# A change to a kernel

A Trainium2 kernel in Tile for eight cores. Each change is traced through the code before it is run; then its result is given, and at the end why.

## The inputs

From the reference program:

~~~python
kernel_name = 'mk_xattn_seq_d1_seqx_r2_3674f1'
~~~

The reference program's inputs, by name, type and shape, before any split over the cores:

~~~text
x: bfloat16 [16, 256, 2048]
ctx_4096: bfloat16 [16, 256, 2048]
mask_Bx1x4096_ff1: bfloat16 [16, 1, 2048]
L0_xattn_W_in: bfloat16 [768, 256]
L0_xattn_b_in: bfloat16 [768]
L0_xattn_W_out: bfloat16 [256, 256]
L0_xattn_b_out: bfloat16 [256]
~~~

## The kernel

This version passes the check below.

~~~python
import numpy as np
import concourse.bass as bass
import concourse.tile as tile
from concourse import libnrt, mybir
BF = mybir.dt.bfloat16
F32 = mybir.dt.float32
ACTF = mybir.ActivationFunctionType
ALU = mybir.AluOpType
PSUM = bass.MemoryType.PSUM
POOL, SP = mybir.EngineType.Pool, mybir.EngineType.SP
STEPS = 8
TOK = 512
C = 256
SCALE = 1.0 / float(np.sqrt(32.0))
EPS = 1e-5
def input_shard_spec():
    act = ("core_a", None, ("core_b", "hbm"))
    return {"x": act, "ctx_4096": act, "mask_Bx1x4096_ff1": act}
def _routes():
    arms = [libnrt.ArmIdentity(k, n=128) for k in range(128)]
    return {a.logical: a.pa for a in arms}
def kernel(tc, ins, outs):
    nc = tc.nc
    x, ctx, msk = ins["x"], ins["ctx_4096"], ins["mask_Bx1x4096_ff1"]
    w_in, b_in = ins["L0_xattn_W_in"], ins["L0_xattn_b_in"]
    w_out, b_out = ins["L0_xattn_W_out"], ins["L0_xattn_b_out"]
    out = outs[0]
    pa_of = _routes()
    eye = np.eye(128, dtype=np.float32)
    sel = np.zeros((8, 32, 4), np.float32)
    for r in range(8):
        for q in range(4):
            for s in range(4):
                sel[r, (r // 4 * 4 + q) * 4 + s, s] = 1.0 / 2048.0
    eye_d = nc.inline_tensor(eye, name="eye_const")
    sel_d = nc.inline_tensor(sel, name="sel_const")
    from contextlib import ExitStack
    with ExitStack() as es:
        def pool(name, bufs, **k):
            return es.enter_context(tc.tile_pool(name=name, bufs=bufs, **k))
        cst = pool("cst", 1)
        big = pool("big", 1)
        wk = pool("wk", 2)
        ps_s = pool("ps_s", 2, space=PSUM)
        ps_p = pool("ps_p", 4, space=PSUM)
        ra = [big.tile([128, 2, 4, TOK], BF, name=f"ra{p}") for p in range(STEPS)]
        rb = [big.tile([128, 2, 4, TOK], BF, name=f"rb{p}") for p in range(STEPS)]
        gat = [cst.tile([32, 128], F32, name=f"gat{p}") for p in range(STEPS)]
        cc = es.enter_context(tc.collective(
            replica_groups=[list(range(8))],
            shared_outs=[t[:] for t in ra] + [t[:] for t in rb] + [t[:] for t in gat],
            sems=2 * STEPS,
        ))
        es.enter_context(tc.manual_schedule(engines={mybir.EngineType.PE, mybir.EngineType.Activation, mybir.EngineType.DVE, POOL, SP}))
        win = cst.tile([128, 6, C], BF, name="win")
        wout = cst.tile([128, 2, C], BF, name="wout")
        idf = cst.tile([128, 128], F32, name="idf")
        bt = cst.tile([6, 128], BF, name="bt")
        mrow = cst.tile([32, 128], BF, name="mrow")
        mqr = cst.tile([32, 2, 64], BF, name="mqr")
        mrhs = cst.tile([128, STEPS, TOK], BF, name="mrhs")
        brow = cst.tile([128, C], BF, name="brow")
        bor = cst.tile([33, C], BF, name="bor")
        nc.gpsimd.memset(mrhs[:], 0.0)
        nc.gpsimd.memset(brow[:], 0.0)
        selt = cst.tile([32, 4], F32, name="selt")
        ctall = big.tile([128, STEPS, 2, TOK], BF, name="ctall")
        xall = big.tile([128, STEPS, 2, TOK], BF, name="xall")
        ct = [ctall[:, p] for p in range(STEPS)]
        xt = [xall[:, p] for p in range(STEPS)]
        def load(eng, dst, src, p):
            eng.dma_start(out=dst[p], in_=src[p].rearrange("(k p) t -> p k t", p=128))
        mq_src = msk.rearrange("b o (jj jp c q) -> c (b o jj) jp q", jj=2, jp=2, c=2, q=64)
        nc.sync.dma_start(out=win[:, 0:4], in_=w_in[0:512].rearrange("(m p) c -> p m c", p=128))
        nc.scalar.dma_start(out=idf[:], in_=eye_d[:, :])
        load(nc.sync, ct, ctx, 0)
        nc.scalar.dma_start(out=win[:, 4:6], in_=w_in[512:768].rearrange("(m p) c -> p m c", p=128))
        nc.sync.dma_start(out=bt[0:6, :], in_=b_in.rearrange("(m p) -> m p", p=128))
        nc.sync.dma_start(out=mrow[:], in_=msk.rearrange("b o (j t) -> (b o j) t", t=128))
        for c2 in range(2):
            nc.sync.dma_start(out=mqr[c2 * 16:(c2 + 1) * 16], in_=mq_src[c2])
        nc.sync.dma_start(out=wout[:], in_=w_out.rearrange("(m p) c -> p m c", p=128))
        pid = nc.sync.partition_id()
        load(nc.sync, ct, ctx, 1)
        for r in (0, 32):
            nc.scalar.dma_start(out=bor[r:r + 1, :], in_=b_out.rearrange("(o c) -> o c", o=1))
            nc.scalar.dma_start(out=mrhs[r:r + 1], in_=msk.rearrange("b o t -> o b t"))
        load(nc.sync, xt, x, 0)
        load(nc.sync, ct, ctx, 2)
        load(nc.sync, xt, x, 1)
        nc.sync.dma_start(out=selt[:], in_=sel_d[bass.ds(pid, 1)].rearrange("o r s -> (o r) s"))
        load(nc.sync, ct, ctx, 3)
        load(nc.sync, xt, x, 2)
        for p in range(4, STEPS):
            load(nc.sync, ct, ctx, p)
            load(nc.sync, xt, x, p - 1)
        load(nc.sync, xt, x, STEPS - 1)
        idb = cst.tile([128, 128], BF, name="idb")
        nc.vector.tensor_copy(idb[:], idf[:])
        mh = cst.tile([128, 2], F32, name="mh")
        nc.gpsimd.memset(mh[:], -0.5)
        wT = cst.tile([128, 2, 768], BF, name="wT")
        woT = cst.tile([128, 2, C], BF, name="woT")
        for g in range(2):
            for kt in range(2):
                n = 4 if g == 0 else 2
                t = ps_p.tile([128, 2, 512], BF, name="tw", tag="p")
                for m in range(n):
                    nc.tensor.transpose(t[:, 0, m * 128:(m + 1) * 128], win[:, g * 4 + m, kt * 128:(kt + 1) * 128], idb[:])
                eng = nc.vector.tensor_copy if kt == 0 else nc.scalar.copy
                eng(wT[:, kt, g * 512:g * 512 + n * 128], t[:, 0, 0:n * 128])
        bcol_ps = ps_p.tile([128, 6], BF, name="bcolp", tag="p")
        nc.tensor.transpose(bcol_ps[:], bt[:], idb[0:6, 0:6])
        bcol = cst.tile([128, 6], F32, name="bcol")
        bvb = cst.tile([128, 2, 33], BF, name="bvb")
        nc.vector.tensor_copy(bcol[:], bcol_ps[:])
        nc.vector.tensor_copy(bvb[:], bcol_ps[:, 4:6].unsqueeze(2).broadcast_to([128, 2, 33]))
        m01 = cst.tile([32, 2, 64], F32, name="m01")
        anyk = cst.tile([32, 2], F32, name="anyk")
        meff = cst.tile([32, 2, 64], BF, name="meff")
        mk = cst.tile([128, STEPS, 4], F32, name="mk")
        mq = cst.tile([128, 2, STEPS, 2], F32, name="mq")
        bfull = cst.tile([33, C], F32, name="bfull")
        bhi = cst.tile([33, C], BF, name="bhi")
        def masks():
            nc.vector.tensor_scalar(out=m01[:], in0=mrow[:].rearrange("r (c k) -> r c k", c=2), scalar1=0.0, scalar2=None, op0=ALU.is_gt)
            nc.vector.tensor_reduce(out=anyk[:], in_=m01[:], axis=mybir.AxisListType.X, op=ALU.max)
            nc.vector.tensor_scalar(out=anyk[:], in0=anyk[:], scalar1=-1.0, scalar2=1.0, op0=ALU.mult, op1=ALU.add)
            nc.vector.tensor_tensor(out=meff[:], in0=m01[:], in1=anyk[:].unsqueeze(2).broadcast_to([32, 2, 64]), op=ALU.max)
            mk_ps = ps_p.tile([128, 64], BF, name="mkp", tag="p")
            nc.tensor.transpose(mk_ps[:, 0:32], meff[:].rearrange("r c k -> r (c k)"), idb[0:32, 0:32])
            nc.tensor.transpose(mk_ps[:, 32:64], mqr[:].rearrange("r c k -> r (c k)"), idb[0:32, 0:32])
            nc.vector.tensor_copy(mk[:].rearrange("p a b -> p (a b)"), mk_ps[:, 0:32])
            nc.vector.tensor_copy(mq[:].rearrange("p a b c -> p (a b c)"), mk_ps[:, 32:64])
        def outweights():
            t = ps_p.tile([128, 2, 512], BF, name="two", tag="p")
            for kt in range(2):
                for m in range(2):
                    nc.tensor.transpose(t[:, kt, m * 128:(m + 1) * 128], wout[:, m, kt * 128:(kt + 1) * 128], idb[:])
            nc.vector.tensor_copy(woT[:], t[:, :, 0:C])
            b2_ps = ps_p.tile([33, C], F32, name="b2p", tag="p")
            for kt in range(2):
                nc.tensor.matmul(b2_ps[:], bvb[:, kt], woT[:, kt], start=(kt == 0), stop=(kt == 1))
            for r in (0, 32):
                nc.vector.tensor_tensor(out=bfull[r:r + 1], in0=b2_ps[r:r + 1], in1=bor[r:r + 1], op=ALU.add)
            nc.vector.tensor_copy(brow[0:1], bfull[0:1])
            nc.vector.tensor_copy(bhi[32:33], bfull[32:33])
            nc.vector.tensor_tensor(out=brow[32:33], in0=bfull[32:33], in1=bhi[32:33], op=ALU.subtract)
        Q, K, V, A, U, ATT, ST, MV, RS = ({} for _ in range(9))
        rc = cst.tile([128, STEPS, 2, 2, 8], F32, name="rc")
        def vones(p):
            V[p] = wk.tile([128, 4, 8, 33], BF, name="v")
            nc.gpsimd.tensor_copy(V[p][:, :, :, 32:33], mk[:, p].unsqueeze(2).unsqueeze(3).broadcast_to([128, 4, 8, 1]))
        def qproj(p):
            Q[p] = wk.tile([128, 2, TOK], BF, name="q", bufs=1)
            ps = ps_s.tile([128, 2, TOK], F32, name="qp", tag="s")
            for m in range(2):
                for kt in range(2):
                    nc.tensor.matmul(ps[:, m], wT[:, kt, m * 128:(m + 1) * 128], ct[p][:, kt], start=(kt == 0), stop=(kt == 1), skip_group_check=True)
                nc.vector.tensor_scalar(out=Q[p][:, m], in0=ps[:, m], scalar1=bcol[:, m:m + 1], scalar2=None, op0=ALU.add)
        def kproj(p):
            K[p] = wk.tile([128, 2, TOK], BF, name="k", bufs=1)
            ps = ps_s.tile([128, 2, TOK], F32, name="kp", tag="s")
            for m in range(2):
                for kt in range(2):
                    nc.tensor.matmul(ps[:, m], wT[:, kt, (m + 2) * 128:(m + 3) * 128], ct[p][:, kt], start=(kt == 0), stop=(kt == 1), skip_group_check=True)
                (nc.scalar.copy if m == 0 else nc.vector.tensor_copy)(K[p][:, m], ps[:, m])
        def vproj(p, jj):
            ps = ps_p.tile([128, 2, C], F32, name="vp", tag="p")
            for jp in range(2):
                j = jj * 2 + jp
                for kt in range(2):
                    nc.tensor.matmul(ps[:, jp], ct[p][:, kt, j * 128:(j + 1) * 128], wT[:, kt, 512:768], start=(kt == 0), stop=(kt == 1), skip_group_check=True)
            for jp in range(2):
                j = jj * 2 + jp
                nc.scalar.activation(V[p][:, j, :, 0:32], ps[:, jp].rearrange("p (h d) -> p h d", h=8), ACTF.Copy, scale=mk[:, p, j:j + 1])
        def scores(p):
            s = [ps_s.tile([128, 2, 4, 2, 64], F32, name="sc", tag="s") for _ in range(2)]
            A[p] = [wk.tile([128, 2, 4, 2, 64], BF, name=f"a{rr}") for rr in range(2)]
            q, k = Q[p], K[p]
            for j in range(4):
                for hf in range(2):
                    for c2 in range(2):
                        for r in range(4):
                            tk = slice((2 * j + c2) * 64, (2 * j + c2 + 1) * 64)
                            nc.tensor.matmul(s[r // 2][c2 * 64:(c2 + 1) * 64, r % 2, j, hf], k[32 * r:32 * r + 32, hf, tk], q[32 * r:32 * r + 32, hf, tk],
                                             start=True, stop=True, skip_group_check=True)
            for rr in range(2):
                nc.scalar.activation(A[p][rr][:], s[rr][:], ACTF.Exp, scale=SCALE)
        def values(p):
            a, v = A[p], V[p]
            U[p] = [[ps_p.tile([128, 8, 33], F32, name="u", tag="p") for c2 in range(2)] for jj in range(2)]
            for jj in range(2):
                for h in range(8):
                    for jp in range(2):
                        for c2 in range(2):
                            j = jj * 2 + jp
                            nc.tensor.matmul(U[p][jj][c2][jp * 64:(jp + 1) * 64, h], a[h % 4 // 2][c2 * 64:(c2 + 1) * 64, h % 2, j, h // 4],
                                             v[c2 * 64:(c2 + 1) * 64, j, h], start=True, stop=True, skip_group_check=True)
        def weigh(p):
            rm = wk.tile([128, 2, 2, 8], F32, name="rm")
            att = ATT[p] = wk.tile([128, 2, 2, 8, 32], BF, name="att", bufs=1)
            for jj in range(2):
                for c2 in range(2):
                    nc.vector.reciprocal(rc[:, p, jj, c2].unsqueeze(2), U[p][jj][c2][:, :, 32:33])
            nc.vector.tensor_tensor(out=rm[:], in0=rc[:, p], in1=mq[:, :, p].rearrange("p c j -> p j c").unsqueeze(3).broadcast_to([128, 2, 2, 8]), op=ALU.mult)
            for jj in range(2):
                for c2 in range(2):
                    nc.vector.tensor_tensor(out=att[:, jj, c2], in0=U[p][jj][c2][:, :, 0:32], in1=rm[:, jj, c2].unsqueeze(2).broadcast_to([128, 8, 32]), op=ALU.mult)
        def turn(p):
            tp = ps_p.tile([128, 2, 512], BF, name="tp", tag="p")
            for jj in range(2):
                for c2 in range(2):
                    for ch in range(2):
                        tv = tp[:, ch, jj * 256:(jj + 1) * 256].rearrange("p (j c q) -> p c j q", j=2, c=2)
                        nc.tensor.transpose(tv[:, c2], ATT[p][:, jj, c2].rearrange("p h d -> p (h d)")[:, ch * 128:(ch + 1) * 128], idb[:])
                nc.scalar.copy(ct[p][:, :, jj * 256:(jj + 1) * 256], tp[:, :, jj * 256:(jj + 1) * 256])
        def outproj(p):
            ST[p] = wk.tile([128, 4], F32, name="st")
            for m in range(2):
                ps = ps_p.tile([128, TOK], F32, name="op", tag="p")
                for kt in range(2):
                    nc.tensor.matmul(ps[:], woT[:, kt, m * 128:(m + 1) * 128], ct[p][:, kt], start=(kt == 0), stop=False)
                nc.tensor.matmul(ps[:], brow[:, m * 128:(m + 1) * 128], mrhs[:, p], start=False, stop=True)
                nc.vector.scalar_tensor_tensor(out=ra[p][:, m, 0], in0=ps[:], scalar=0.0, in1=xt[p][:, m], op0=ALU.add, op1=ALU.add, accum_out=ST[p][:, m:m + 1])
        def squares(p):
            for m in range(2):
                junk = wk.tile([128, TOK], BF, name="junk", bufs=1)
                nc.scalar.activation(junk[:], ra[p][:, m, 0], ACTF.Square, accum_out=ST[p][:, 2 + m:3 + m])
        def sums(p):
            stp = ps_p.tile([4, 128], F32, name="stp", tag="p")
            nc.tensor.transpose(stp[:], ST[p][:], idf[:])
            sts = wk.tile([4, 128], F32, name="sts")
            nc.vector.tensor_copy(sts[:], stp[:])
            inc = cc.remote_dma_broadcast_einops(gat[p][:], sts[:], remote_sem=cc.sems[p], repeat="R p f -> S (R p) f")
            return inc
        def moments(p, inc):
            cc.wait_inc(cc.sems[p], inc, acquire=[gat[p][:]])
            tot = ps_p.tile([128, 4], F32, name="tot", tag="p")
            nc.tensor.matmul(tot[:], gat[p][:], selt[:], start=True, stop=True)
            mv = MV[p] = wk.tile([128, 4], F32, name="mv")
            nc.vector.tensor_copy(mv[:], tot[:])
            m2 = wk.tile([128, 2], F32, name="m2")
            nc.vector.tensor_tensor(out=m2[:], in0=mv[:, 0:2], in1=mv[:, 0:2], op=ALU.mult)
            var = wk.tile([128, 2], F32, name="var")
            nc.vector.scalar_tensor_tensor(out=var[:], in0=mv[:, 2:4], scalar=EPS, in1=m2[:], op0=ALU.add, op1=ALU.subtract)
            rs = RS[p] = wk.tile([128, 2], F32, name="rs")
            nc.gpsimd.tensor_tensor(out=rs[:], in0=var[:], in1=mh[:], op=ALU.pow)
        def norm(p):
            for m in range(2):
                nc.vector.tensor_scalar(out=ra[p][:, m, 0], in0=ra[p][:, m, 0], scalar1=MV[p][:, m:m + 1], scalar2=RS[p][:, m:m + 1], op0=ALU.subtract, op1=ALU.mult)
        ov = out.rearrange("n (h c) (r t) -> n c h r t", h=2, r=4)
        def ship(p):
            for arm in tc.SwitchCoreId([POOL, SP], n=128):
                rank = arm.logical % 8
                if rank:
                    to = pa_of[arm.logical - rank]
                    dst = ra[p][:, :, rank] if rank < 4 else rb[p][:, :, rank - 4]
                    for h in range(2):
                        cc.remote_dma(dst[:, h], ra[p][:, h, 0], remote_sem=cc.sems[STEPS + p], pid=to.pnc, routing_id=to.rid,
                                      dma_engine_mask=libnrt.get_dma_mask_from_physical(arm.pa.phys, to.phys))
                else:
                    n_inc = 2 * sum(bin(libnrt.get_dma_mask_from_physical(pa_of[arm.logical + r].phys, arm.pa.phys)).count("1") for r in range(1, 8))
                    cc.wait_inc(cc.sems[STEPS + p], n_inc, acquire=[ra[p][:], rb[p][:]])
                    nc.sync.dma_start(out=ov[p], in_=ra[p][:])
                    nc.sync.dma_start(out=ov[8 + p], in_=rb[p][:])
        INC = {}
        N = STEPS
        qproj(0)
        kproj(0)
        masks()
        vones(0)
        vproj(0, 0)
        vproj(0, 1)
        scores(0)
        outweights()
        for i in range(N + 2):
            if i + 1 < N:
                vones(i + 1)
            if i >= 2:
                moments(i - 2, INC[i - 2])
            if 1 <= i <= N:
                outproj(i - 1)
                squares(i - 1)
            if i >= 2:
                norm(i - 2)
            if i + 1 < N:
                qproj(i + 1)
                kproj(i + 1)
            if 1 <= i <= N:
                INC[i - 1] = sums(i - 1)
            if i < N:
                values(i)
                weigh(i)
            if i >= 2:
                ship(i - 2)
            if i + 1 < N:
                vproj(i + 1, 0)
                vproj(i + 1, 1)
            if i < N:
                turn(i)
            if i + 1 < N:
                scores(i + 1)
~~~

## The check

Each version is built for the chip and then run in the instruction-level simulator with its race detector on. The run must end, and the outputs must be finite and agree with the reference within bounds. A version can fail by a data race, a semaphore race, a deadlock, NaN or inf, wrong values, a read of memory that it has not written, or a refusal by the build. The simulator fills memory that was never written with NaN and refuses most reads of bytes that still belong to an earlier tile. Tile gives a tile its slot at its first write; tiles of one tag take their slots in the order in which the code first writes them, while other ready work may be reordered; a deadlock over slots is found when the kernel is built. The race detector takes semaphore waits and drains, with what follows from them, as order. Queue order serves between TensorE's matmuls and transposes, except in the row-tile case below; on another engine it does not order a compute instruction's write after an earlier compute instruction's read, whatever the distance. It also counts as data races, when nothing orders them, two engines on one PSUM bank and 32-partition quadrant, reads included; two matmuls from different row tiles of one tiling mode into one bank and quadrant; and two Pool instructions in which different Q7 cores both read or both write the same 16 partitions, the cores being counted from each operand's start partition. A wait on an engine's compute instruction covers its earlier compute instructions. Most reads of SBUF or PSUM bytes last written under another tensor's name are refused, padding included.

## Change 1, to the kernel above

~~~diff
--- before.py
+++ after.py
@@ -41,7 +41,7 @@
         cst = pool("cst", 1)
         big = pool("big", 1)
         wk = pool("wk", 2)
-        ps_s = pool("ps_s", 2, space=PSUM)
+        ps_s = pool("ps_s", 4, space=PSUM)
         ps_p = pool("ps_p", 4, space=PSUM)
         ra = [big.tile([128, 2, 4, TOK], BF, name=f"ra{p}") for p in range(STEPS)]
         rb = [big.tile([128, 2, 4, TOK], BF, name=f"rb{p}") for p in range(STEPS)]
@@ -151,41 +151,43 @@
         def vones(p):
             V[p] = wk.tile([128, 4, 8, 33], BF, name="v")
             nc.gpsimd.tensor_copy(V[p][:, :, :, 32:33], mk[:, p].unsqueeze(2).unsqueeze(3).broadcast_to([128, 4, 8, 1]))
+        def proj(p, m):
+            ps = ps_s.tile([128, TOK], F32, name="qk", tag="s")
+            for kt in range(2):
+                nc.tensor.matmul(ps[:], wT[:, kt, m * 128:(m + 1) * 128], ct[p][:, kt], start=(kt == 0), stop=(kt == 1))
+            return ps
         def qproj(p):
             Q[p] = wk.tile([128, 2, TOK], BF, name="q", bufs=1)
-            ps = ps_s.tile([128, 2, TOK], F32, name="qp", tag="s")
+            ps = [proj(p, m) for m in range(2)]
             for m in range(2):
-                for kt in range(2):
-                    nc.tensor.matmul(ps[:, m], wT[:, kt, m * 128:(m + 1) * 128], ct[p][:, kt], start=(kt == 0), stop=(kt == 1), skip_group_check=True)
-                nc.vector.tensor_scalar(out=Q[p][:, m], in0=ps[:, m], scalar1=bcol[:, m:m + 1], scalar2=None, op0=ALU.add)
+                nc.vector.tensor_scalar(out=Q[p][:, m], in0=ps[m][:], scalar1=bcol[:, m:m + 1], scalar2=None, op0=ALU.add)
         def kproj(p):
             K[p] = wk.tile([128, 2, TOK], BF, name="k", bufs=1)
-            ps = ps_s.tile([128, 2, TOK], F32, name="kp", tag="s")
-            for m in range(2):
-                for kt in range(2):
-                    nc.tensor.matmul(ps[:, m], wT[:, kt, (m + 2) * 128:(m + 3) * 128], ct[p][:, kt], start=(kt == 0), stop=(kt == 1), skip_group_check=True)
-                (nc.scalar.copy if m == 0 else nc.vector.tensor_copy)(K[p][:, m], ps[:, m])
-        def vproj(p, jj):
-            ps = ps_p.tile([128, 2, C], F32, name="vp", tag="p")
-            for jp in range(2):
-                j = jj * 2 + jp
-                for kt in range(2):
-                    nc.tensor.matmul(ps[:, jp], ct[p][:, kt, j * 128:(j + 1) * 128], wT[:, kt, 512:768], start=(kt == 0), stop=(kt == 1), skip_group_check=True)
-            for jp in range(2):
-                j = jj * 2 + jp
-                nc.scalar.activation(V[p][:, j, :, 0:32], ps[:, jp].rearrange("p (h d) -> p h d", h=8), ACTF.Copy, scale=mk[:, p, j:j + 1])
+            ps = [proj(p, m + 2) for m in range(2)]
+            nc.scalar.copy(K[p][:, 0], ps[0][:])
+            nc.vector.tensor_copy(K[p][:, 1], ps[1][:])
+        def vproj(p):
+            for jj in range(2):
+                ps = ps_s.tile([128, 2, C], F32, name="vp", tag="s")
+                for jp in range(2):
+                    j = jj * 2 + jp
+                    for kt in range(2):
+                        nc.tensor.matmul(ps[:, jp], ct[p][:, kt, j * 128:(j + 1) * 128], wT[:, kt, 512:768], start=(kt == 0), stop=(kt == 1), skip_group_check=True)
+                for jp in range(2):
+                    j = jj * 2 + jp
+                    nc.scalar.activation(V[p][:, j, :, 0:32], ps[:, jp].rearrange("p (h d) -> p h d", h=8), ACTF.Copy, scale=mk[:, p, j:j + 1])
         def scores(p):
-            s = [ps_s.tile([128, 2, 4, 2, 64], F32, name="sc", tag="s") for _ in range(2)]
-            A[p] = [wk.tile([128, 2, 4, 2, 64], BF, name=f"a{rr}") for rr in range(2)]
+            s = [ps_s.tile([128, 4, 2, 64], F32, name="sc", tag="s") for _ in range(4)]
+            A[p] = [wk.tile([128, 4, 2, 64], BF, name=f"a{rr}") for rr in range(4)]
             q, k = Q[p], K[p]
             for j in range(4):
                 for hf in range(2):
                     for c2 in range(2):
                         for r in range(4):
                             tk = slice((2 * j + c2) * 64, (2 * j + c2 + 1) * 64)
-                            nc.tensor.matmul(s[r // 2][c2 * 64:(c2 + 1) * 64, r % 2, j, hf], k[32 * r:32 * r + 32, hf, tk], q[32 * r:32 * r + 32, hf, tk],
+                            nc.tensor.matmul(s[r][c2 * 64:(c2 + 1) * 64, j, hf], k[32 * r:32 * r + 32, hf, tk], q[32 * r:32 * r + 32, hf, tk],
                                              start=True, stop=True, skip_group_check=True)
-            for rr in range(2):
+            for rr in range(4):
                 nc.scalar.activation(A[p][rr][:], s[rr][:], ACTF.Exp, scale=SCALE)
         def values(p):
             a, v = A[p], V[p]
@@ -195,26 +197,27 @@
                     for jp in range(2):
                         for c2 in range(2):
                             j = jj * 2 + jp
-                            nc.tensor.matmul(U[p][jj][c2][jp * 64:(jp + 1) * 64, h], a[h % 4 // 2][c2 * 64:(c2 + 1) * 64, h % 2, j, h // 4],
+                            nc.tensor.matmul(U[p][jj][c2][jp * 64:(jp + 1) * 64, h], a[h % 4][c2 * 64:(c2 + 1) * 64, j, h // 4],
                                              v[c2 * 64:(c2 + 1) * 64, j, h], start=True, stop=True, skip_group_check=True)
         def weigh(p):
             rm = wk.tile([128, 2, 2, 8], F32, name="rm")
-            att = ATT[p] = wk.tile([128, 2, 2, 8, 32], BF, name="att", bufs=1)
+            ATT[p] = [[wk.tile([128, 8, 32], BF, name=f"att{jj}{c2}", bufs=1) for c2 in range(2)] for jj in range(2)]
             for jj in range(2):
                 for c2 in range(2):
                     nc.vector.reciprocal(rc[:, p, jj, c2].unsqueeze(2), U[p][jj][c2][:, :, 32:33])
             nc.vector.tensor_tensor(out=rm[:], in0=rc[:, p], in1=mq[:, :, p].rearrange("p c j -> p j c").unsqueeze(3).broadcast_to([128, 2, 2, 8]), op=ALU.mult)
             for jj in range(2):
                 for c2 in range(2):
-                    nc.vector.tensor_tensor(out=att[:, jj, c2], in0=U[p][jj][c2][:, :, 0:32], in1=rm[:, jj, c2].unsqueeze(2).broadcast_to([128, 8, 32]), op=ALU.mult)
+                    nc.vector.tensor_tensor(out=ATT[p][jj][c2][:], in0=U[p][jj][c2][:, :, 0:32], in1=rm[:, jj, c2].unsqueeze(2).broadcast_to([128, 8, 32]), op=ALU.mult)
         def turn(p):
-            tp = ps_p.tile([128, 2, 512], BF, name="tp", tag="p")
+            tp = [ps_p.tile([128, 2, 256], BF, name="tp", tag="p") for _ in range(2)]
             for jj in range(2):
                 for c2 in range(2):
                     for ch in range(2):
-                        tv = tp[:, ch, jj * 256:(jj + 1) * 256].rearrange("p (j c q) -> p c j q", j=2, c=2)
-                        nc.tensor.transpose(tv[:, c2], ATT[p][:, jj, c2].rearrange("p h d -> p (h d)")[:, ch * 128:(ch + 1) * 128], idb[:])
-                nc.scalar.copy(ct[p][:, :, jj * 256:(jj + 1) * 256], tp[:, :, jj * 256:(jj + 1) * 256])
+                        tv = tp[jj][:, ch].rearrange("p (j c q) -> p c j q", j=2, c=2)
+                        nc.tensor.transpose(tv[:, c2], ATT[p][jj][c2][:].rearrange("p h d -> p (h d)")[:, ch * 128:(ch + 1) * 128], idb[:])
+            for jj in range(2):
+                nc.scalar.copy(ct[p][:, :, jj * 256:(jj + 1) * 256], tp[jj][:])
         def outproj(p):
             ST[p] = wk.tile([128, 4], F32, name="st")
             for m in range(2):
@@ -270,33 +273,33 @@
         kproj(0)
         masks()
         vones(0)
-        vproj(0, 0)
-        vproj(0, 1)
+        vproj(0)
         scores(0)
         outweights()
         for i in range(N + 2):
             if i + 1 < N:
                 vones(i + 1)
+            if 1 <= i <= N:
+                outproj(i - 1)
             if i >= 2:
                 moments(i - 2, INC[i - 2])
             if 1 <= i <= N:
-                outproj(i - 1)
                 squares(i - 1)
-            if i >= 2:
-                norm(i - 2)
             if i + 1 < N:
                 qproj(i + 1)
                 kproj(i + 1)
+            if i < N:
+                values(i)
             if 1 <= i <= N:
                 INC[i - 1] = sums(i - 1)
+            if i >= 2:
+                norm(i - 2)
             if i < N:
-                values(i)
                 weigh(i)
             if i >= 2:
                 ship(i - 2)
             if i + 1 < N:
-                vproj(i + 1, 0)
-                vproj(i + 1, 1)
+                vproj(i + 1)
             if i < N:
                 turn(i)
             if i + 1 < N:
~~~

### Trace

1. The diff in order.
- `ps_s` goes from 2 to 4 buffers; tag "s" tiles shrink from 4 KiB to 2 KiB.
- New `proj` gives one [128, 512] F32 tile per `m`; `qproj` and `kproj` each take two and evacuate after both.
- `vproj(p)` merges both halves and moves from tag "p" to tag "s".
- `scores` uses four `s` tiles and four `A` tiles instead of two; `values` indexes `a[h % 4]`.
- `weigh` splits `att` into four tiles; `turn` uses two `tp` tiles of tag "p", and both copies follow all transposes.
- In the loop, `outproj(i-1)` precedes `moments(i-2)`; `values(i)` precedes `sums(i-1)`; `norm(i-2)` follows `sums(i-1)`; `weigh(i)` stays after them.

2. PSUM space. Before: tag "s" was 2 × 2 banks and tag "p" 4 × 1, making 8. Now the largest "s" tile is 512 × 4 = 2048 bytes, one bank, so 4 + 4 = 8 banks. The eight banks of 2 KiB are filled exactly.

3. `proj`. `ps[:]` is one bank; `start=(kt == 0), stop=(kt == 1)` is one accumulation group over it. In `kproj`, `proj(p, m + 2)` selects `wT` columns 256 to 512, the same as `(m + 2) * 128` before. Bias column `bcol[:, m:m+1]` is unchanged. Two groups never share a bank here.

4. Do the four "s" slots block? Iteration 0: `qproj(1)` 2, `kproj(1)` 2, `vproj(1)` 2, `scores(1)` 4. `scores(0)` filled all four, and its four Exp activations on ScalarE come before everything in the loop. Each projection tile is read by DVE or ScalarE right after its matmuls, and `vproj`'s by the activations inside `jj`. For `scores(1)`, slots are freed by `kproj`'s two copies and the `vproj` activations, all earlier in the code. No reader sits behind a later claimant. Closed.

5. Scores and row tiles. `s[r][c2 * 64:(c2 + 1) * 64, j, hf]` is written only by row group `r`; each of the four tiles has its own bank. Before, `r % 2` was a stride of 4 × 2 × 64 × 4 = 2048 bytes, also a bank. The two `c2` values use different column halves. Thus matmuls from different row tiles do not meet in a bank, which is the condition the Trainium skill's PSUM page sets. `A[p][rr]` holds 512 bf16 per partition; `a[h % 4]` with `[.., j, h // 4]` matches `r = h % 4`, `hf = h // 4`. Bytes: 4 × 1 KiB × 2 buffers, equal to 2 × 2 KiB × 2. Closed.

6. `weigh` and `turn`. Each `att{jj}{c2}` is 8 × 32 × 2 = 512 bytes; four make the old 2 KiB. Each is fully written before `turn` reads it. `tp[jj][:, ch]` has 256 columns, split as j=2, c=2, q=64, and `tv[:, c2]` receives 128 columns in even runs starting on 4-byte boundaries. The copy into `ct[p][:, :, jj*256:(jj+1)*256]` has shape [128, 2, 256] on both sides. Two banks, two tiles; no sharing with the ScalarE read. Closed.

7. Moved `outproj`/`moments`. `outproj(i-1)` reads `ct[i-1]` from `turn(i-1)` of the previous iteration, and writes `ST[i-1]` before `squares`. `tot` of tag "p" comes after two "op" tiles whose DVE readers precede. `norm(i-2)` has `MV` and `RS` from `moments`, and still precedes `ship(i-2)`. Data is right. Closed.

8. Moved `values` before `sums`: do four "p" slots suffice? At i = 1 the code first runs `values(1)`:
`U[p] = [[ps_p.tile([128, 8, 33], F32, name="u", tag="p") for c2 in range(2)] for jj in range(2)]`
Each is 8 × 33 × 4 = 1056 bytes, padded to a bank. Four tiles take all four slots. Their only readers are in `weigh(1)`: the reciprocals and the multiplies into `ATT[p][jj][c2]`.
Next is `sums(0)`: `stp = ps_p.tile([4, 128], F32, name="stp", tag="p")`, first written by `nc.tensor.transpose(stp[:], ST[p][:], idf[:])`. This is the fifth tile of tag "p", so the transpose waits for `U[1][0][0]` to be released, that is for the DVE multiply of `weigh(1)`.

9. Can that release come? DVE code order at i = 1 is: `outproj(0)`, `qproj(2)`, `kproj(2)`, then `nc.vector.tensor_copy(sts[:], stp[:])` of `sums(0)`, then `weigh(1)`. The copy needs the transpose; the transpose needs the multiply of `weigh(1)`; that multiply stands behind the copy on DVE. If DVE keeps code order, this is a cycle: PE transpose → DVE copy → DVE `weigh` → slot → PE transpose.

10. Does DVE keep code order? `tc.manual_schedule(engines={... PE, Activation, DVE, POOL, SP})` names DVE and every other engine used, and the loop's interleaving is written by hand. If ready work could pass, `weigh(1)` depends on nothing in `sums(0)`, and DVE could run it first, which breaks the cycle. The call's name and its full engine list favour fixed order.

11. Did the old order have the cycle? There `sums(i-1)` came before `values(i)`: `stp` was allocated and copied by DVE first, then four U tiles, then `weigh`. The fourth U tile could wait for `stp`'s copy, which preceded it on DVE. So the old order was sound under fixed order too, and the four slots were enough.

12. Other trips: i = 0 has no `sums`; at i = 8 `values` is absent, so `stp` finds a free slot. Every i from 1 to 7 has the cycle, beginning with i = 1.

13. Weighing. Steps 2 to 7 close: banks, indices, row tiles and data order are sound. Step 8 holds every "p" slot by tiles whose readers come after a DVE copy that itself needs a fifth slot. Under the hand-ordered schedule this cannot proceed, and the build would find the slot deadlock at `sums(0)`. The remaining doubt is only whether the scheduler may pull `weigh` forward. The forecast is a deadlock.

Verdict before the run: it deadlocks (chance of passing: 20 in 100).

### Result

The version deadlocked.

~~~text
concourse.bass_interp.DeadlockException: Deadlock detected!
Tile stp_663 (needed by I-664, InstMatmult from kernel.py::235) is waiting for a slot of tag 'p' of pool 'ps_p' (bufs=4); all of that tag's slots are held by u_595, u_596, u_597, u_598.
If the tiles on a line above must be live at the same time, raise bufs= for their tag or give some of them another tag.
Core 0, ins I-666, InstTensorCopy from kernel.py::237 deadlocked waiting for instruction I-664, InstMatmult from kernel.py::235 to complete in instruction I-666
Core 0, ins I-667, InstRemoteDMABroadcastHostgenTriggerAnt from kernel.py::238 deadlocked waiting for instruction I-666, InstTensorCopy from kernel.py::237 to complete in instruction I-667
Core 0, ins I-673, InstReciprocal from kernel.py::207 deadlocked waiting for instruction I-666, InstTensorCopy from kernel.py::237 to start in instruction I-673
Core 0, ins I-674, InstReciprocal from kernel.py::207 deadlocked waiting for instruction I-673, InstReciprocal from kernel.py::207 to start in instruction I-674
Core 0, ins I-675, InstReciprocal from kernel.py::207 deadlocked waiting for instruction I-674, InstReciprocal from kernel.py::207 to start in instruction I-675
Core 0, ins I-677, InstTensorTensor from kernel.py::208 deadlocked waiting for instruction I-674, InstReciprocal from kernel.py::207 to complete in instruction I-677
Core 0, ins I-677, InstTensorTensor from kernel.py::208 deadlocked waiting for instruction I-676, InstReciprocal from kernel.py::207 to complete in instruction I-677
Core 0, ins I-677, InstTensorTensor from kernel.py::208 de
~~~

## Trying a fix

Step 8 found it, with step 9's cycle: stp_663 is its fifth tile of tag 'p', u_595 to u_598 are its four U tiles, and I-673 is the `weigh` reciprocal behind copy I-666. `stp` needs a slot that no U tile holds; tag "s" supplies one.

~~~diff
--- before.py
+++ after.py
@@ -232,5 +232,5 @@
                 nc.scalar.activation(junk[:], ra[p][:, m, 0], ACTF.Square, accum_out=ST[p][:, 2 + m:3 + m])
         def sums(p):
-            stp = ps_p.tile([4, 128], F32, name="stp", tag="p")
+            stp = ps_s.tile([4, 128], F32, name="stp", tag="s")
             nc.tensor.transpose(stp[:], ST[p][:], idf[:])
             sts = wk.tile([4, 128], F32, name="sts")
~~~

In tag "s", `stp` follows the four tiles of `qproj` and `kproj`, whose DVE and ScalarE readers all stand earlier, so the transpose can proceed and `weigh` follows its copy. The later `vproj` and `scores` tiles wait only for earlier readers. A slot stays one bank, so the total stays eight. The four U tiles still fill tag "p", but `turn` claims it after `weigh`. A remaining risk is a race that the deadlock hid. Chance of passing: 90 in 100.

The patched version passed the check.

The run confirms that moving `stp` to tag "s" ends the cycle with `values(i)` still ahead of `sums(i-1)`; it was not run on a chip. The patch cures the fault and gives up one "s" slot to `stp` until its copy. The forecast's "follows the four tiles of `qproj` and `kproj`" holds on trips 1 to 6; on trips 7 and 8 those calls are absent. By the same reading, calling `sums` before `values` would also end the cycle, undoing that reordering; that version was not run.

## Why change 1 failed

The deciding rule is that a tile waits for a free slot of its tag while the engine keeps its order; it comes from the message and the check's text. In the kernel before the change, `sums(i-1)` preceded `values(i)`, so the `sts` copy came on DVE before any reader of U, and `stp` had released its slot without waiting for `weigh(i)`.

On a chip. The build stops while the instructions are being ordered, so no program exists and nothing reaches a chip.

The trace in hindsight. Step 8 decided it, and step 9 draws the cycle that the message prints.

Step 10's doubt whether DVE keeps code order was a guess about `manual_schedule`; the message's words "to start", between two DVE instructions, settle it.

Step 12's "i from 1 to 7" is right: `values` needs i < 8 and `sums` needs i ≥ 1.

To carry over. When calls are reordered in a hand-ordered Tile schedule, count per tag the tiles that are written and not yet released; once they fill the tag's `bufs`, a further tile of that tag closes a cycle if its first write, or work that needs that write, stands in an engine's fixed order ahead of the uses that must finish before any of them is released.
